# A change to a kernel

A Trainium2 kernel in raw Bass. Each change is traced through the code before it is run; then its result is given, and at the end why.

## The inputs

From the reference program:

~~~python
kernel_name = 'mk_audio_tower_d1_tok_audfeat512_r4_549df8'
~~~

The reference program's inputs, by name, type and shape:

~~~text
x: float32 [32, 1024, 48]
L0_tok_chan_w: float32 [64, 8]
L0_tok_chan_b: float32 [64, 8]
L0_tok_conv_w: float32 [128, 512, 8]
L0_tok_marker: float32 [128]
L0_attn_qkv_w: float32 [384, 128]
L0_attn_qkv_b: float32 [384]
L0_attn_out_w: float32 [128, 128]
L0_attn_out_b: float32 [128]
L0_ffn_Wg: float32 [128, 8]
L0_ffn_bg: float32 [8]
L0_ffn_W1: float32 [8, 128, 128]
L0_ffn_b1: float32 [8, 128]
L0_ffn_W2: float32 [8, 128, 128]
L0_ffn_b2: float32 [8, 128]
~~~

## The kernel

This version passes the check below. Parts that the changes do not touch are left out, as marked.

~~~python
from contextlib import ExitStack
import numpy as np
import concourse.bass as bass
from concourse import mybir
ALU = mybir.AluOpType
ACT = mybir.ActivationFunctionType
F32 = mybir.dt.float32
F32R = mybir.dt.float32r
I32 = mybir.dt.int32
AX = mybir.AxisListType
P = 128
BATCH, T_RAW, CHANS = 32, 1024, 48
PATCH, PER_CHAN, MAX_CHANS = 8, 8, 64
TOKENS = T_RAW // PATCH
HID = 128
HEADS, HD = 8, 16
EXPERTS = 8
KCH = PATCH * CHANS // P
GB = 4
GROUPS = BATCH // GB
GT = GB * TOKENS
TILES = BATCH + 1
MT = BATCH
# ... lines 24 to 29 stand in the diff
    for name, n in (("wg", EXPERTS), ("pe", HID), ("cos", TOKENS), ("sin", TOKENS), ("ident", P), ("headmask", HEADS),
                    ("headrows", P), ("rank", EXPERTS), ("cw", KCH * PER_CHAN), ("cb", KCH * PER_CHAN),
                    ("marker", HID), ("bias", 5), ("ob", HID), ("bg", EXPERTS),
                    ("b1", EXPERTS), ("parity", 2), ("low_key", 1), ("hide_high", 1),
                    ("row_parity", 2), ("low_row", 1)):
        COLS[name] = (at, n)
        at += n
    return at
NCOLS = _columns()
def audio_tower_kernel(nc, xt, convw, consts, wqkv, wo, w1, w2, b2bd, out):
    parts_dram = nc.dram_tensor("parts_dram", [GROUPS, 2, HEADS, 2, HD, GT], F32).ap()
    km_dram = nc.dram_tensor("km_dram", [HEADS, HD], F32).ap()
    ctx = ExitStack()
    with ctx:
        def sb(name, shape, dt=F32):
            return ctx.enter_context(nc.sbuf_tensor(name, shape, dt))
        def sem(name):
            return ctx.enter_context(nc.semaphore(name))
        cst = sb("cst", [P, NCOLS])
        def const(name):
            at, n = COLS[name]
            return cst[:, at:at + n]
# ... lines 52 to 55 left out
        pe_bias = sb("pe_bias", [P, HID])
        x_sb = sb("x_sb", [P, XSLOTS, KCH, GT])
        h = sb("h", [P, TILES, HID])
        stats = sb("stats", [P, TILES, 6])
# ... lines 60 to 63 left out
        wo_sb = sb("wo_sb", [P, HID])
        ident_r = sb("ident_r", [P, P], F32R)
        ones_head = sb("ones_head", [P, 2, 32])
        xn = sb("xn", [P, 2, GB, HID])
        xnT = sb("xnT", [P, 2, GT])
        xnT_m = sb("xnT_m", [P, 1])
        rope_a = sb("rope_a", [P, 2, GB, TOKENS])
        rope_b = sb("rope_b", [P, 2, GB, TOKENS])
        q32 = sb("q32", [P, GB, TOKENS])
        k_all = sb("k_all", [P, BATCH, TOKENS])
        v_all = sb("v_all", [P, BATCH, HID])
# ... lines 75 to 79 left out
        negmax = sb("negmax", [P, 2, HEADS])
        negm = [sb(f"negm{s}", [P, P], F32R) for s in range(2)]
        probs = sb("probs", [P, 2, HEADS, TOKENS])
# ... lines 83 to 88 stand in the diff
        qm = sb("qm", [P, 2])
        km_pad = sb("km_pad", [P, P])
        km_rows = sb("km_rows", [P, HEADS // 2])
# ... lines 92 to 94 left out
        qm_shift = sb("qm_shift", [P, 2 * 120 + HEADS])
        vm_heads, bv_wide = cbw[:, 0, :], cbw[:, 1, :]
        qm_tiled = cbw[:, 2, :].rearrange("p (a h) -> p a h", h=HEADS)
        vm_row = sb("vm_row", [1, HID])
# ... lines 99 to 101 left out
        mq = sb("mq", [P, 2, 4])
        attT_m = sb("attT_m", [P, BATCH])
        conv_flat = conv_sb[:, :, :, :].rearrange("p a b c -> p (a b c)")
# ... lines 105 to 117 stand in the diff
        gate = x_flat[:, at + TE:at + 2 * TE].rearrange("p (n e) -> p n e", n=TILES)
# ... lines 119 to 125 stand in the diff
            return banks[:, n:n + k, :].rearrange("p a b -> p (a b)")
# ... lines 127 to 130 left out
        x_in = [sem(f"x_in{s}") for s in range(XSLOTS)]
        memsets_done = sem("memsets_done")
        pool_memsets = sem("pool_memsets")
        dve_chain = sem("dve_chain")
# ... lines 135 to 143 left out
        stats_done = sem("stats_done")
# ... lines 145 to 155 left out
        ready = {k: sem(f"{k}_ready") for k in ("xnT", "q", "qp", "k", "kp", "v", "smk", "out")}
        taken = {k: sem(f"{k}_taken") for k in ("xnT", "q", "qp", "k", "kp", "v", "smk", "out")}
# ... lines 158 to 163 left out
        v_kept = sem("v_kept")
# ... lines 165 to 174 left out
        pv_done = sem("pv_done")
        norm_done = sem("norm_done")
        mq_step = sem("mq_step")
        mq_max = sem("mq_max")
        mq_exp = sem("mq_exp")
        mq_norm = sem("mq_norm")
        mq_copied = sem("mq_copied")
        mq_att = sem("mq_att")
        x2n_done = sem("x2n_done")
        x2t_ready = sem("x2t_ready")
        x2t_taken = sem("x2t_taken")
        x2_kept = sem("x2_kept")
        logits_ready = sem("logits_ready")
        logits_taken = sem("logits_taken")
        gap_done = sem("gap_done")
        gap_exp = sem("gap_exp")
        gate_done = sem("gate_done")
        wgrp_done = sem("wgrp_done")
        wT_ready = sem("wT_ready")
        wT_taken = sem("wT_taken")
        b2_ready = sem("b2_ready")
# ... lines 196 to 204 left out
        def groups(eng, step):
            step(0, 0)
            with eng.Fori(1, GROUPS - 4, 2) as g:
                step(g, 1)
# ... lines 209 to 214 stand in the diff
            sp.dma_start(conv_sb[:, :, :, :], convw).then_inc(conv_in, 16)
            for g in range(XSLOTS):
                sp.dma_start(x_sb[:, g, :, :], xt[g]).then_inc(x_in[g], 16)
            sp.dma_start(wqkv_sb[:, :, :], wqkv).then_inc(weights_in, 16)
            sp.dma_start(wo_sb[:, :], wo).then_inc(weights_in, 16)
            for g in range(XSLOTS, GROUPS):
                sp.wait_ge(tok_done, g - XSLOTS + 1)
                sp.dma_start(x_sb[:, g - XSLOTS, :, :], xt[g]).then_inc(x_in[g - XSLOTS], 16)
# ... lines 223 to 246 left out
            def hold(signal, value):
                sp.wait_ge(signal, value)
                if not isinstance(value, int):
                    sp.sem_inc(sp_held, 1)
# ... lines 251 to 294 left out
        def _(pool):
            def hold(signal, value):
                pool.wait_ge(signal, value)
                if not isinstance(value, int):
                    pool.sem_inc(pool_held, 1)
            for s in range(2):
                pool.memset(q_stack[s][:, :, :, :].bitcast(F32), 0.0).then_inc(pool_memsets, 1)
            def stage_a(g, s, first):
# ... lines 303 to 308 left out
                for which, halves in ((0, ("q", "qp")), (1, ("k", "kp"))):
# ... lines 310 to 324 left out
                    pool.tensor_tensor(lo, x32, hi, ALU.subtract).then_inc(done, 1)
                if not isinstance(g, int) or g >= 1:
                    keep_v(g - 1, 1 - s)
            def keep_v(g, s):
                hold(taken["v"], g + 1)
                pool.tensor_copy(v_all[:, bass.ds(g * GB, GB), :], v_fix[:, s]).then_inc(v_kept, 1)
# ... lines 331 to 335 left out
            keep_v(GROUPS - 1, 1)
# ... lines 337 to 362 stand in the diff
            def take_v(g, s):
                act.wait_ge(ready["v"], g + 1)
                if not isinstance(g, int) or g >= 2:
                    act.wait_ge(v_kept, g - 1)
                nc.scalar.copy(v_fix[:, s], bank(7).rearrange("p (b n) -> p b n", b=GB)).then_inc(taken["v"], 1)
            def take_smk(g):
                act.wait_ge(ready["smk"], g + 1)
                nc.scalar.copy(smk_sb[:, bass.ds(g * GB, GB), :], bank(7).rearrange("p (b n) -> p b n", b=GB)[:, :, 0:HEADS]
                               ).then_inc(taken["smk"], 1)
            def exps(n, b, late):
                act.wait_ge(scored, n + 1)
                if late:
                    act.wait_ge(pv_done, n - 1)
# ... lines 376 to 379 left out
                at, _ = COLS["hide_high"]
                nc.scalar.activation(pmk_hid[:, b % 2, :], mk, ACT.Exp, bias=cst[:, at:at + 1],
                                     scale=SCALE).then_inc(exp_done, 1)
            def step(g, s):
                static = isinstance(g, int)
                for b in range(GB):
                    exps(g * GB + b, b, not static or g * GB + b >= 2)
                    if b == 0 and not (static and g + 2 >= GROUPS):
                        take_xnT(g + 2, s)
                    if b == 0 and not (static and g + 1 >= GROUPS):
# ... lines 390 to 449 stand in the diff
            links = [0]
            def link(ins):
                links[0] += 1
                ins.then_inc(dve_chain, 1)
                dve.wait_ge(dve_chain, links[0])
            v.memset(ones[:, :], 1.0).then_inc(h_done, 1)
            v.memset(km_pad[:, :], 0.0).then_inc(taken["out"], 1)
            v.memset(qm_shift[:, :], 0.0).then_inc(h_done, 1)
# ... lines 458 to 468 left out
            for table, acc in (("cb", cbw), ("cw", weff)):
                at, _ = COLS[table]
                for d in range(PER_CHAN):
                    for j in range(KCH):
# ... lines 473 to 476 left out
                        else:
                            ins = v.scalar_tensor_tensor(out=acc[:, j, :], in0=conv_sb[:, j, d, :], scalar=w,
# ... lines 479 to 503 left out
            def layernorm_scales(first, n):
                tiles = bass.ds(first, n)
                me, se, mo, so = (stats[:, tiles, c] for c in (1, 2, 4, 5))
                t = [ln_tmp[:, c, 0:n] for c in range(5)]
                y = rstd[:, tiles]
                v.tensor_tensor(t[0], me, mo, ALU.add)
                v.tensor_tensor(t[1], me, mo, ALU.subtract)
                link(v.tensor_tensor(t[2], se, so, ALU.add))
                link(v.tensor_tensor(t[3], t[1], t[1], ALU.mult))
                link(v.scalar_tensor_tensor(out=t[1], in0=t[3], scalar=float(HID) / 4, in1=t[2],
                                            op0=ALU.mult, op1=ALU.add))
# ... lines 515 to 521 stand in the diff
                    link(v.scalar_tensor_tensor(out=y, in0=t[2], scalar=1.5, in1=y,
                                                op0=ALU.add, op1=ALU.mult))
                link(v.scalar_tensor_tensor(out=shift[:, tiles], in0=t[0], scalar=-0.5, in1=y,
                                            op0=ALU.mult, op1=ALU.mult))
            dve.wait_ge(stats_done, GROUPS)
            layernorm_scales(0, TILES)
            def normalize(dst, n):
                return v.tensor_scalar(dst, h[:, bass.ds(n, 1), :].rearrange("p a n -> p (a n)"),
                                       rstd[:, bass.ds(n, 1)], shift[:, bass.ds(n, 1)], ALU.mult, ALU.add)
            normalize(xn[:, 1, 0, :], MT).then_inc(setup_xn, 1)
            dve.wait_ge(setup_ready, 1)
            v.tensor_copy(xnT_m[:, :], bank(3)[:, 0:1]).then_inc(setup_taken, 1)
            bias_at, _ = COLS["bias"]
# ... lines 535 to 544 left out
            v.tensor_scalar(qm_shift[:, 120:120 + HEADS], const("headmask"), qm[:, 0:1], None, ALU.mult)
# ... lines 546 to 617 left out
            def stack_km():
                dve.wait_ge(km_in, 8 * 16)
                low, _ = COLS["low_row"]
                at, _ = COLS["row_parity"]
# ... lines 622 to 635 left out
                take(name, 1)
# ... lines 637 to 642 stand in the diff
                ahead = not (static and g + 2 >= GROUPS)
                last = static and g == GROUPS - 1
# ... lines 645 to 647 left out
                split_pmk(n, 0)
# ... lines 649 to 660 stand in the diff
                    negmax_of(n + 4, 0, 1 - s, g + 2, True)
# ... lines 662 to 749 stand in the diff
                    t = h[0:rows, bass.ds(g * GB + b, 1), :].rearrange("p a n -> p (a n)")
                    w = gate[0:rows, bass.ds(g * GB + b, 1), e]
                    ins = v.scalar_tensor_tensor(out=t, in0=bank(2 + e % 2)[0:rows, b * P:b * P + P],
# ... lines 753 to 770 stand in the diff
            pe.wait_ge(memsets_done, 1)
# ... lines 772 to 806 left out
            def project(name, g, s):
# ... lines 808 to 814 left out
                mm(bank(7 if c % 2 == 0 else 6), wqkv_sb[:, c, :], xnT[:, s, :], start=True,
                   stop=True).then_inc(ready[name], 1)
            def project_v(g, s):
                pe.wait_ge(taken["smk"], g + 1)
# ... lines 819 to 821 left out
                ins.then_inc(ready["v"], 1)
            def marker_scores(g):
                pe.wait_ge(taken["k"], g + 1)
                pe.wait_ge(q_split, g + 1)
                for b in range(GB):
# ... lines 827 to 838 stand in the diff
                                 start=(e == 0), stop=(e == 1))
                ins.then_inc(ready["out"], 1)
# ... lines 841 to 871 left out
            def weigh(n, b, s):
# ... lines 873 to 882 left out
                for e in range(2):
                    for r in range(HEADS // 2):
# ... lines 885 to 890 stand in the diff
                return (g - s) * (8 * NQ) + 16 * NQ, (g - s) * (8 * NK) + 16 * NK
# ... lines 892 to 903 left out
            def step(g, s):
                static = isinstance(g, int)
                first = static and g == 0
                ahead = not (static and g + 2 >= GROUPS)
                last = static and g == GROUPS - 1
                n = g * GB
                score(n, 0, s)
                if not first:
                    weigh(n - 1, GB - 1, 1 - s)
                score_max(n + 2, 2, s, None)
                if ahead:
# ... lines 915 to 926 stand in the diff
                    score_max(n + 4, 0, 1 - s, landed(g + 1, 1 - s))
# ... lines 928 to 1001 stand in the diff
                mm(bank(e % 2)[:, 0:cols], w1_sb[:, e, :], x2T[:, bass.ds(g * GT, cols)], start=True,
                   stop=True).then_inc(hid_ready, 1)
            def expert_out(n, e, tiles, rows, late):
# ... lines 1005 to 1007 left out
                for b in range(tiles):
# ... lines 1009 to 1048 stand in the diff
    from concourse import bacc
    from concourse.bass_utils import run_bass_kernel_spmd
# ... lines 1051 to 1057 left out
    def rows(t):
# ... lines 1059 to 1063 left out
    half = HD // 2
# ... lines 1065 to 1076 left out
    bias = np.stack([b[0], b[0][swap], b[1], b[1][swap], b[2]], 1)
# ... lines 1078 to 1105 left out
~~~

## The check

Each version is built for the chip and then run in the instruction-level simulator with its race detector on. The run must end, and the outputs must be finite and agree with the reference within bounds. A version can fail by a data race, a semaphore race, a deadlock, NaN or inf, wrong values, a read of memory that it has not written, or a refusal by the build. The simulator fills memory that was never written with NaN and refuses most reads of bytes that still belong to an earlier tile.

## Change 1, to the kernel above

~~~diff
--- before.py
+++ after.py
@@ -24,6 +24,7 @@
 EPS = 1e-5
 SCALE = HD ** -0.5
 XSLOTS = 4
+EARLY = 5
 COLS = {}
 def _columns():
     at = 0
@@ -83,6 +84,7 @@
         pmk = sb("pmk", [P, 2, TOKENS])
         pmk_hid = sb("pmk_hid", [P, 2, TOKENS], F32R)
         pmk_parts = sb("pmk_parts", [P, 2, TOKENS], F32R)
+        rec = sb("rec", [P, 2, TOKENS])
         attT = sb("attT", [P, 2, GB, 2, TOKENS])
         wo_head = sb("wo_head", [P, 2, HID])
         obias = sb("obias", [P, HID])
@@ -105,13 +107,13 @@
         w1_sb = conv_flat[:, 0:EXPERTS * HID].rearrange("p (e n) -> p e n", e=EXPERTS)
         w2_sb = conv_flat[:, EXPERTS * HID:2 * EXPERTS * HID].rearrange("p (e n) -> p e n", e=EXPERTS)
         b2_sb = conv_flat[:, 2 * EXPERTS * HID:(2 * EXPERTS + GB) * HID].rearrange("p (b n) -> p b n", b=GB)
-        rec = x_sb[:, XSLOTS - 1, 0, 0:2 * TOKENS].rearrange("p (s n) -> p s n", s=2)
         x_flat = x_sb[:, :, :, :].rearrange("p a b c -> p (a b c)")
         x2T = x_flat[:, 0:TILES * P]
-        pmq = x_flat[:, 0:2 * (P + 1)].rearrange("p (a n) -> p a n", a=2)
-        pmm = x_flat[0:1, 7 * P:9 * P].rearrange("p (a n) -> p a n", a=2)
-        pmqT = x_flat[:, 3 * P:5 * P].rearrange("p (a n) -> p a n", a=2)
-        mq_sel = x_flat[:, 5 * P:5 * P + BATCH * HEADS].rearrange("p (b h) -> p b h", b=BATCH)
+        ra, rb = (t[:, :, :, :].rearrange("p a b c -> p (a b c)") for t in (rope_a, rope_b))
+        pmq = ra[:, 0:2 * (P + 1)].rearrange("p (a n) -> p a n", a=2)
+        pmm = ra[0:1, 4 * P:6 * P].rearrange("p (a n) -> p a n", a=2)
+        pmqT = rb[:, 0:2 * P].rearrange("p (a n) -> p a n", a=2)
+        mq_sel = rb[:, 2 * P:2 * P + BATCH * HEADS].rearrange("p (b h) -> p b h", b=BATCH)
         TE = TILES * EXPERTS
         at = TILES * P
         logits = x_flat[:, at:at + TE].rearrange("p (n e) -> p n e", n=TILES)
@@ -119,7 +121,7 @@
         gt = x_flat[:, at + 2 * TE:at + 6 * TE].rearrange("p (a n e) -> p a n e", a=4, n=TILES)
         gs = x_flat[:, at + 6 * TE:at + 7 * TE].rearrange("p (a n) -> p a n", a=8)
         hid = probs[:, :, :, :].rearrange("p a b c -> p a (b c)")[:, :, 0:GT]
-        wgrp = pe_bias[:, 0:2 * GB * EXPERTS].rearrange("p (s n) -> p s n", s=2)
+        wgrp = pe_bias[:, 0:GB * EXPERTS]
         wgrpT = sb("wgrpT", [P, P])
         banks = ctx.enter_context(nc.psum_tensor("banks", [P, 8, 512], F32))
         def bank(n, k=1):
@@ -209,6 +211,20 @@
                 step(g + 1, 0)
             for g in range(GROUPS - 3, GROUPS):
                 step(g, g % 2)
+        def between(steps, g, e):
+            if isinstance(g, int) and g < 3 and e % 3 == 1:
+                step = steps.get(3 * g + e // 3 + 1)
+                if step:
+                    step()
+        def ffn_groups(eng, experts):
+            for g in range(3):
+                experts(g)
+            with eng.Fori(3, GROUPS - 1, 1) as g:
+                experts(g)
+            experts(GROUPS - 1)
+            experts(GROUPS, BATCH)
+        def part(n):
+            return slice(0, EARLY * GB) if n == 0 else slice(EARLY * GB, TILES)
         @block.sync
         def _(sp):
             sp.dma_start(cst[:, :], consts).then_inc(consts_in, 16)
@@ -337,26 +353,39 @@
             def keep(g, s):
                 hold(x2t_taken, g + 1)
                 pool.tensor_copy(x2T[:, bass.ds(g * GT, GT)], xnT[:, s, :]).then_inc(x2_kept, 1)
-            with pool.Fori(0, GROUPS - 1, 2) as g:
+            def regroup(g):
+                if not isinstance(g, int) or g >= 1:
+                    hold(wT_ready, g)
+                pool.tensor_copy(wgrp[:, :].rearrange("p (b e) -> p b e", b=GB),
+                                 gate[:, bass.ds(g * GB, GB), :]).then_inc(wgrp_done, 1)
+            with pool.Fori(0, EARLY - 2, 2) as g:
                 keep(g, 0)
                 keep(g + 1, 1)
+            keep(EARLY - 1, 0)
+            pool.wait_ge(gate_done, 1)
+            regroup(0)
+            regroup(1)
+            for g in range(EARLY, GROUPS):
+                keep(g, g % 2)
+            regroup(2)
+            regroup(3)
             pool.wait_ge(x2t_taken, GROUPS + 1)
             pool.tensor_copy(x2T[:, GROUPS * GT:], xnT[:, 0, 0:P]).then_inc(x2_kept, 1)
-            pool.wait_ge(gate_done, 1)
-            def regroup(g, s):
-                if not isinstance(g, int):
-                    hold(wT_ready, g - 1)
-                pool.tensor_copy(wgrp[:, s, :].rearrange("p (b e) -> p b e", b=GB),
-                                 gate[:, bass.ds(g * GB, GB), :]).then_inc(wgrp_done, 1)
-            regroup(0, 0)
-            regroup(1, 1)
-            with pool.Fori(2, GROUPS - 1, 2) as g:
-                regroup(g, 0)
-                regroup(g + 1, 1)
+            regroup(4)
+            pool.wait_ge(gate_done, 2)
+            with pool.Fori(EARLY, GROUPS, 1) as g:
+                regroup(g)
         @block.scalar
         def _(act):
             act.wait_ge(consts_in, 16)
             nc.scalar.copy(ident_r[:, :], const("ident")).then_inc(ident_r_done, 1)
+            def take_x2(g):
+                s = g % 2
+                act.wait_ge(x2t_ready, g + 1)
+                if g >= 2:
+                    act.wait_ge(x2_kept, g - 1)
+                    act.wait_ge(logits_ready, g - 1)
+                nc.scalar.copy(xnT[:, s, :], bank(6)).then_inc(x2t_taken, 1)
             def take_xnT(g, s):
                 act.wait_ge(ready["xnT"], g + 1)
                 nc.scalar.copy(xnT[:, s, :], bank(6)).then_inc(taken["xnT"], 1)
@@ -390,60 +419,58 @@
                         take_v(g + 1, 1 - s)
                     if b == 3 and not (static and g + 2 >= GROUPS):
                         take_smk(g + 2)
+                    if static and g == GROUPS - 2 and b in (1, 2):
+                        take_x2(b - 1)
+                    if static and g == GROUPS - 1 and b < 3:
+                        take_x2(b + 2)
             take_xnT(0, 0)
             take_smk(0)
             take_v(0, 0)
             take_xnT(1, 1)
             take_smk(1)
             groups(act, step)
-            for half in range(2):
-                act.wait_ge(mq_max, half + 1)
-                nc.scalar.activation(pmq[:, half, :], bank(6 + half)[:, 0:P + 1], ACT.Exp,
-                                     bias=mq[:, half, 1:2], scale=SCALE,
-                                     accum_out=mq[:, half, 2:3]).then_inc(mq_exp, 1)
-            def take_x2(g, s):
-                act.wait_ge(x2t_ready, g + 1)
-                if not isinstance(g, int) or g >= 2:
-                    act.wait_ge(x2_kept, g - 1)
-                    act.wait_ge(logits_ready, g - 1)
-                nc.scalar.copy(xnT[:, s, :], bank(s)).then_inc(x2t_taken, 1)
-            take_x2(0, 0)
-            take_x2(1, 1)
-            with act.Fori(2, GROUPS - 1, 2) as g:
-                take_x2(g, 0)
-                take_x2(g + 1, 1)
-            act.wait_ge(x2t_ready, GROUPS + 1)
-            act.wait_ge(x2_kept, GROUPS - 1)
-            act.wait_ge(logits_ready, GROUPS - 1)
-            nc.scalar.copy(xnT[:, 0, 0:P], bank(0)[:, 0:P]).then_inc(x2t_taken, 1)
-            act.wait_ge(gap_done, 1)
-            nc.scalar.activation(gs[:, 3, :], gs[:, 2, :], ACT.Exp).then_inc(gap_exp, 1)
+            def gap_weight(n):
+                act.wait_ge(gap_done, n + 1)
+                t = part(n)
+                nc.scalar.activation(gs[:, 3, t], gs[:, 2, t], ACT.Exp).then_inc(gap_exp, 1)
+            gap_weight(0)
+            def marker_softmax():
+                act.wait_ge(mq_max, 2)
+                for half in range(2):
+                    nc.scalar.activation(pmq[:, half, :], bank(7)[:, 256 * half:256 * half + P + 1], ACT.Exp,
+                                         bias=mq[:, half, 1:2], scale=SCALE,
+                                         accum_out=mq[:, half, 2:3]).then_inc(mq_exp, 1)
+            def take_last_x2():
+                act.wait_ge(x2t_ready, GROUPS + 1)
+                act.wait_ge(x2_kept, GROUPS - 1)
+                act.wait_ge(logits_ready, GROUPS - 1)
+                nc.scalar.copy(xnT[:, 0, 0:P], bank(6)[:, 0:P]).then_inc(x2t_taken, 1)
+            BETWEEN = {
+                1: lambda: (take_x2(5), marker_softmax()), 2: lambda: take_x2(6), 3: lambda: take_x2(7),
+                7: take_last_x2, 9: lambda: gap_weight(1),
+            }
             def gelu(n, e, cols, late):
                 act.wait_ge(hid_ready, n + 1)
                 if late:
                     act.wait_ge(y_ready, n - 1)
+                else:
+                    act.wait_ge(pv_done, BATCH)
                 at, _ = COLS["b1"]
                 nc.scalar.activation(hid[:, e % 2, 0:cols], bank(e % 2)[:, 0:cols], ACT.Gelu,
                                      bias=cst[:, at + e:at + e + 1]).then_inc(gelu_done, 1)
-            def experts(g, first=False):
+            def experts(g, cols=GT):
+                static = isinstance(g, int)
+                rows = GB * EXPERTS if cols == GT else EXPERTS
                 for e in range(EXPERTS):
-                    gelu(g * EXPERTS + e, e, GT, not first or e >= 2)
+                    gelu(g * EXPERTS + e, e, cols, not static or g >= 1 or e >= 2)
                     if e == 1:
                         act.wait_ge(wT_ready, g + 1)
-                        if not first:
+                        if not static or g >= 1:
                             act.wait_ge(b2_ready, g)
-                        nc.scalar.copy(wgrpT[0:GB * EXPERTS, :],
-                                       bank(5)[0:GB * EXPERTS, 0:P]).then_inc(wT_taken, 1)
-            experts(0, True)
-            with act.Fori(1, GROUPS, 1) as g:
-                experts(g)
-            for e in range(EXPERTS):
-                gelu(GROUPS * EXPERTS + e, e, BATCH, True)
-                if e == 1:
-                    act.wait_ge(wT_ready, GROUPS + 1)
-                    act.wait_ge(b2_ready, GROUPS)
-                    nc.scalar.copy(wgrpT[0:EXPERTS, 0:BATCH],
-                                   bank(5)[0:EXPERTS, 0:BATCH]).then_inc(wT_taken, 1)
+                        nc.scalar.copy(wgrpT[0:rows, 0:min(cols, P)],
+                                       bank(5)[0:rows, 0:min(cols, P)]).then_inc(wT_taken, 1)
+                    between(BETWEEN, g, e)
+            ffn_groups(act, experts)
         @block.vector
         def _(dve):
             v = nc.vector
@@ -515,7 +542,7 @@
                 link(v.tensor_scalar(t[4], t[1], 1.0 / HID, EPS, ALU.mult, ALU.add))
                 link(v.tensor_scalar(y.bitcast(I32), t[4].bitcast(I32), -0.5, float(0x5f3759df),
                                      ALU.mult, ALU.add))
-                for _ in range(4):
+                for _ in range(3):
                     link(v.tensor_tensor(t[1], y, y, ALU.mult))
                     link(v.scalar_tensor_tensor(out=t[2], in0=t[1], scalar=-0.5, in1=t[4],
                                                 op0=ALU.mult, op1=ALU.mult))
@@ -637,6 +664,50 @@
             stack_km()
             negmax_of(0, 0, 0, 1, False)
             negmax_of(1, 1, 0, None, False)
+            def x2(g):
+                s = g % 2
+                if g >= 2:
+                    dve.wait_ge(x2t_ready, g - 1)
+                else:
+                    dve.wait_ge(ready["xnT"], GROUPS)
+                for b in range(GB):
+                    ins = normalize(xn[:, s, b, :], g * GB + b)
+                ins.then_inc(x2n_done, 1)
+            def take_logits(g, n=GB):
+                dve.wait_ge(logits_ready, g + 1)
+                v.tensor_tensor(logits[:, g * GB:g * GB + n, :],
+                                bank(7)[:, 0:n * P].rearrange("p (b e) -> p b e", b=n)[:, :, 0:EXPERTS],
+                                const("bg").rearrange("p (a e) -> p a e", a=1).to_broadcast([P, n, EXPERTS]),
+                                ALU.add).then_inc(logits_taken, 1)
+            def wide(t):
+                n = t.shape[-1]
+                return t.rearrange("p (n a) -> p n a", a=1).to_broadcast([P, n, EXPERTS])
+            def best(scores, top, pick, tmp, t):
+                n = t.stop - t.start
+                rank = const("rank").rearrange("p (a e) -> p a e", a=1).to_broadcast([P, n, EXPERTS])
+                link(v.tensor_reduce(top, scores, AX.X, ALU.max))
+                link(v.tensor_tensor(tmp, scores, wide(top), ALU.is_equal))
+                link(v.tensor_tensor(tmp, tmp, rank, ALU.mult))
+                link(v.tensor_reduce(gs[:, 7, t], tmp, AX.X, ALU.max))
+                link(v.tensor_tensor(pick, tmp, wide(gs[:, 7, t]), ALU.is_equal))
+            def gates_up_to_gap(n):
+                t = part(n)
+                dve.wait_ge(logits_taken, EARLY if n == 0 else GROUPS + 1)
+                best(logits[:, t, :], gs[:, 0, t], gt[:, 0, t], gt[:, 2, t], t)
+                link(v.scalar_tensor_tensor(out=gt[:, 3, t], in0=gt[:, 0, t], scalar=-3.0e38,
+                                            in1=logits[:, t, :], op0=ALU.mult, op1=ALU.add))
+                best(gt[:, 3, t], gs[:, 1, t], gt[:, 1, t], gt[:, 2, t], t)
+                v.tensor_tensor(gs[:, 2, t], gs[:, 1, t], gs[:, 0, t], ALU.subtract).then_inc(gap_done, 1)
+            def gates_from_gap(n):
+                t = part(n)
+                dve.wait_ge(gap_exp, n + 1)
+                link(v.tensor_scalar(gs[:, 4, t], gs[:, 3, t], 1.0, None, ALU.add))
+                link(v.reciprocal(gs[:, 5, t], gs[:, 4, t]))
+                link(v.tensor_tensor(gs[:, 6, t], gs[:, 5, t], gs[:, 3, t], ALU.mult))
+                v.tensor_tensor(gt[:, 2, t], gt[:, 0, t], wide(gs[:, 5, t]), ALU.mult)
+                link(v.tensor_tensor(gt[:, 3, t], gt[:, 1, t], wide(gs[:, 6, t]), ALU.mult))
+                v.tensor_tensor(gate[:, t, :], gt[:, 2, t], gt[:, 3, t], ALU.add).then_inc(gate_done, 1)
+                dve.wait_ge(gate_done, n + 1)
             def dve_step(g, s):
                 static = isinstance(g, int)
                 first = static and g == 0
@@ -649,12 +720,23 @@
                 negmax_of(n + 2, 2, s, None, True)
                 if not (static and g + 3 >= GROUPS):
                     make_xn(g + 3, 1 - s)
+                if static and g == GROUPS - 2:
+                    dve.wait_ge(stats_done, GROUPS + g - 1)
+                    layernorm_scales(0, (g - 1) * GB)
+                    x2(0)
+                    x2(1)
+                if last:
+                    dve.wait_ge(stats_done, GROUPS + g - 1)
+                    layernorm_scales((g - 2) * GB, GB)
                 norm(n, 0, s)
                 split_pmk(n + 1, 1)
                 negmax_of(n + 3, 3, s, None, True)
                 if ahead:
                     take("q", g + 2)
                     take("qp", g + 2)
+                if last:
+                    take_logits(2)
+                    x2(4)
                 norm(n + 1, 1, s)
                 split_pmk(n + 2, 2)
                 if not last:
@@ -662,88 +744,67 @@
                 if ahead:
                     take("k", g + 2)
                     take("kp", g + 2)
+                if static and g == GROUPS - 2:
+                    take_logits(0)
+                    x2(2)
+                if last:
+                    take_logits(3)
+                    x2(5)
                 norm(n + 2, 2, s)
                 split_pmk(n + 3, 3)
                 if not last:
                     negmax_of(n + 5, 1, 1 - s, None, True)
                 if not first:
                     take_out(g - 1)
+                if static and g == GROUPS - 2:
+                    take_logits(1)
+                    x2(3)
+                if last:
+                    take_logits(4)
             groups(dve, dve_step)
             norm(BATCH - 1, 3, 1)
             take_out(GROUPS - 1)
+            gates_up_to_gap(0)
+            dve.wait_ge(mq_step, 2)
             for half in range(2):
-                dve.wait_ge(mq_step, half + 1)
-                link(v.tensor_reduce(mq[:, half, 0:1], bank(6 + half)[:, 0:P + 1], AX.X, ALU.max))
+                link(v.tensor_reduce(mq[:, half, 0:1], bank(7)[:, 256 * half:256 * half + P + 1], AX.X, ALU.max))
                 v.tensor_scalar(mq[:, half, 1:2], mq[:, half, 0:1], -SCALE, None,
                                 ALU.mult).then_inc(mq_max, 1)
-            for half in range(2):
-                dve.wait_ge(mq_exp, half + 1)
-                link(v.reciprocal(mq[:, half, 3:4], mq[:, half, 2:3]))
-                v.tensor_scalar(pmq[:, half, :], pmq[:, half, :], mq[:, half, 3:4], None,
-                                ALU.mult).then_inc(mq_norm, 1)
-            dve.wait_ge(mq_step, 3)
-            v.tensor_copy(pmqT[:, :, :], bank(4)[:, 0:2 * P].rearrange("p (a n) -> p a n", a=2))
-            v.tensor_copy(pmm[:, :, :],
-                          bank(5)[0:1, 0:2 * P].rearrange("p (a n) -> p a n", a=2)).then_inc(mq_copied, 1)
-            dve.wait_ge(mq_step, 4)
-            link(v.tensor_tensor(mq_sel[:, :, :],
-                                 bank(6)[:, 0:BATCH * HEADS].rearrange("p (b h) -> p b h", b=BATCH),
-                                 const("headmask").rearrange("p (a h) -> p a h", a=1)
-                                 .to_broadcast([P, BATCH, HEADS]), ALU.mult))
-            v.tensor_reduce(attT_m[:, :], mq_sel[:, :, :], AX.X, ALU.add).then_inc(mq_att, 1)
-            dve.wait_ge(mq_step, 5)
-            link(v.tensor_tensor(h[0:BATCH, MT, :], bank(7)[0:BATCH, 0:HID], h[0:BATCH, MT, :], ALU.add))
-            link(v.bn_stats(stats[:, MT, :], h[:, MT, :]))
-            dve.wait_ge(stats_done, 2 * GROUPS)
-            layernorm_scales(0, TILES)
-            def x2(g, s):
-                if not isinstance(g, int) or g >= 2:
-                    dve.wait_ge(x2t_ready, g - 1)
-                for b in range(GB):
-                    ins = normalize(xn[:, s, b, :], g * GB + b)
-                ins.then_inc(x2n_done, 1)
-            def take_logits(g, s, n=GB):
-                dve.wait_ge(logits_ready, g + 1)
-                at, _ = COLS["bg"]
-                v.tensor_tensor(logits[:, bass.ds(g * GB, n), :],
-                                bank(2 + s)[:, 0:n * P].rearrange("p (b e) -> p b e", b=n)[:, :, 0:EXPERTS],
-                                const("bg").rearrange("p (a e) -> p a e", a=1).to_broadcast([P, n, EXPERTS]),
-                                ALU.add).then_inc(logits_taken, 1)
-            x2(0, 0)
-            x2(1, 1)
-            take_logits(0, 0)
-            with dve.Fori(1, GROUPS - 2, 2) as g:
-                x2(g + 1, 0)
-                take_logits(g, 1)
-                x2(g + 2, 1)
-                take_logits(g + 1, 0)
-            dve.wait_ge(x2t_ready, GROUPS - 1)
-            normalize(xn[:, 0, 0, :], MT).then_inc(x2n_done, 1)
-            take_logits(GROUPS - 1, 1)
-            take_logits(GROUPS, 0, 1)
-            dve.wait_ge(logits_taken, GROUPS + 1)
-            def wide(t):
-                return t.rearrange("p (n a) -> p n a", a=1).to_broadcast([P, TILES, EXPERTS])
-            rank = const("rank").rearrange("p (a e) -> p a e", a=1).to_broadcast([P, TILES, EXPERTS])
-            def best(scores, top, pick, tmp):
-                link(v.tensor_reduce(top, scores, AX.X, ALU.max))
-                link(v.tensor_tensor(tmp, scores, wide(top), ALU.is_equal))
-                link(v.tensor_tensor(tmp, tmp, rank, ALU.mult))
-                link(v.tensor_reduce(gs[:, 7, :], tmp, AX.X, ALU.max))
-                link(v.tensor_tensor(pick, tmp, wide(gs[:, 7, :]), ALU.is_equal))
-            best(logits[:, :, :], gs[:, 0, :], gt[:, 0], gt[:, 2])
-            link(v.scalar_tensor_tensor(out=gt[:, 3], in0=gt[:, 0], scalar=-3.0e38, in1=logits[:, :, :],
-                                        op0=ALU.mult, op1=ALU.add))
-            best(gt[:, 3], gs[:, 1, :], gt[:, 1], gt[:, 2])
-            v.tensor_tensor(gs[:, 2, :], gs[:, 1, :], gs[:, 0, :], ALU.subtract).then_inc(gap_done, 1)
-            dve.wait_ge(gap_exp, 1)
-            link(v.tensor_scalar(gs[:, 4, :], gs[:, 3, :], 1.0, None, ALU.add))
-            link(v.reciprocal(gs[:, 5, :], gs[:, 4, :]))
-            link(v.tensor_tensor(gs[:, 6, :], gs[:, 5, :], gs[:, 3, :], ALU.mult))
-            v.tensor_tensor(gt[:, 2], gt[:, 0], wide(gs[:, 5, :]), ALU.mult)
-            link(v.tensor_tensor(gt[:, 3], gt[:, 1], wide(gs[:, 6, :]), ALU.mult))
-            v.tensor_tensor(gate[:, :, :], gt[:, 2], gt[:, 3], ALU.add).then_inc(gate_done, 1)
-            dve.wait_ge(gate_done, 1)
+            gates_from_gap(0)
+            def last_scales():
+                dve.wait_ge(stats_done, 2 * GROUPS)
+                layernorm_scales((GROUPS - 2) * GB, 2 * GB)
+                x2(6)
+            def marker_norm():
+                for half in range(2):
+                    dve.wait_ge(mq_exp, half + 1)
+                    link(v.reciprocal(mq[:, half, 3:4], mq[:, half, 2:3]))
+                    v.tensor_scalar(pmq[:, half, :], pmq[:, half, :], mq[:, half, 3:4], None,
+                                    ALU.mult).then_inc(mq_norm, 1)
+            def marker_copy():
+                dve.wait_ge(mq_step, 3)
+                v.tensor_copy(pmqT[:, :, :], bank(6)[:, 0:2 * P].rearrange("p (a n) -> p a n", a=2))
+                v.tensor_copy(pmm[:, :, :],
+                              bank(6)[0:1, 2 * P:4 * P].rearrange("p (a n) -> p a n", a=2)).then_inc(mq_copied, 1)
+            def marker_heads():
+                dve.wait_ge(mq_step, 4)
+                link(v.tensor_tensor(mq_sel[:, :, :],
+                                     bank(7)[:, 0:BATCH * HEADS].rearrange("p (b h) -> p b h", b=BATCH),
+                                     const("headmask").rearrange("p (a h) -> p a h", a=1)
+                                     .to_broadcast([P, BATCH, HEADS]), ALU.mult))
+                v.tensor_reduce(attT_m[:, :], mq_sel[:, :, :], AX.X, ALU.add).then_inc(mq_att, 1)
+            def marker_residual():
+                dve.wait_ge(mq_step, 5)
+                link(v.tensor_tensor(h[0:BATCH, MT, :], bank(6)[0:BATCH, 0:HID], h[0:BATCH, MT, :], ALU.add))
+                link(v.bn_stats(stats[:, MT, :], h[:, MT, :]))
+                layernorm_scales(MT, 1)
+                dve.wait_ge(x2t_ready, GROUPS - 1)
+                normalize(xn[:, 0, 0, :], MT).then_inc(x2n_done, 1)
+            BETWEEN = {
+                1: last_scales, 2: lambda: (take_logits(5), x2(7)), 3: lambda: (take_logits(6), marker_norm()),
+                4: lambda: (take_logits(7), marker_copy()), 5: marker_heads, 6: marker_residual,
+                8: lambda: (take_logits(GROUPS, 1), gates_up_to_gap(1)), 9: lambda: gates_from_gap(1),
+            }
             def add_y(m, e, g, tiles, rows):
                 dve.wait_ge(y_ready, m + 1)
                 for b in range(tiles):
@@ -753,18 +814,18 @@
                                                  scalar=w, in1=t, op0=ALU.mult, op1=ALU.add)
                 ins.then_inc(y_taken, 1)
                 dve.wait_ge(y_taken, m + 1)
-            def add_experts(g, tiles, rows):
+            def add_experts(g, cols=GT):
+                tiles, rows = (GB, P) if cols == GT else (1, BATCH)
                 for e in range(EXPERTS):
                     add_y(g * EXPERTS + e, e, g, tiles, rows)
+                    between(BETWEEN, g, e)
                     if e == 3:
                         dve.wait_ge(b2_ready, g + 1)
                         t = h[0:rows, bass.ds(g * GB, tiles), :]
                         v.tensor_tensor(t, bank(4)[0:rows, 0:tiles * P].rearrange("p (b n) -> p b n", b=tiles),
                                         t, ALU.add).then_inc(b2_taken, 1)
                         dve.wait_ge(b2_taken, g + 1)
-            with dve.Fori(0, GROUPS, 1) as g:
-                add_experts(g, GB, P)
-            add_experts(GROUPS, 1, BATCH)
+            ffn_groups(dve, add_experts)
         @block.tensor
         def _(pe):
             mm = nc.tensor.matmul
@@ -827,12 +888,14 @@
                     ins = mm(bank(7)[:, b * P:(b + 1) * P], q32[:, b, :], km_pad[:, :],
                              start=True, stop=True)
                 ins.then_inc(ready["smk"], 1)
-            def project_out(g, s, last=False):
+            def project_out(g, s, x2_before=0):
                 pe.wait_ge(norm_done, (g + 1) * GB)
-                if not last:
+                if isinstance(g, int) and g == GROUPS - 1:
+                    pe.wait_ge(taken["out"], g + 1)
+                elif x2_before:
+                    pe.wait_ge(x2t_taken, x2_before)
+                else:
                     pe.wait_ge(taken["kp"], g + 4)
-                else:
-                    pe.wait_ge(taken["out"], g + 1)
                 for b in range(GB):
                     for e in range(2):
                         ins = mm(bank(6)[:, b * P:(b + 1) * P], attT[:, s, b, e, :], wo_head[:, e, :],
@@ -885,6 +948,30 @@
                         ins = mm(od[32 * r:32 * r + 32, 256:384], ones_head[:, e, :],
                                  probs[:, b % 2, 2 * r + e, :], start=False, stop=(e == 1))
                 ins.then_inc(pv_done, 1)
+            def x2(g, before=None, count=None):
+                s = g % 2
+                pe.wait_ge(x2n_done, g + 1)
+                if before is not None:
+                    pe.wait_ge(before, count)
+                else:
+                    pe.wait_ge(x2t_taken, g)
+                for b in range(GB):
+                    ins = nc.tensor.transpose(bank(6)[:, b * P:(b + 1) * P], xn[:, s, b, :], ident)
+                ins.then_inc(x2t_ready, 1)
+            wg_at, _ = COLS["wg"]
+            def gate_logits(g, before=None, tiles=GB):
+                s = g % 2
+                pe.wait_ge(x2t_taken, g + 1)
+                if g == 0:
+                    pe.wait_ge(taken["v"], GROUPS)
+                else:
+                    pe.wait_ge(logits_taken, g)
+                if before is not None:
+                    pe.wait_ge(*before)
+                for b in range(tiles):
+                    ins = mm(bank(7)[:, b * P:(b + 1) * P], xnT[:, s, b * P:(b + 1) * P],
+                             cst[:, wg_at:wg_at + P], start=True, stop=True)
+                ins.then_inc(logits_ready, 1)
             def landed(g, s):
                 if isinstance(g, int):
                     return 16 * NQ * (g // 2 + 1), 16 * NK * (g // 2 + 1)
@@ -915,12 +1002,19 @@
                     transposes(g + 2, s)
                 if not last:
                     project_v(g + 1, 1 - s)
+                else:
+                    x2(2, taken["out"], g)
                 score(n + 1, 1, s)
                 weigh(n, 0, s)
                 score_max(n + 3, 3, s, None)
                 if ahead:
                     project("q", g + 2, s)
                     project("qp", g + 2, s)
+                elif not last:
+                    x2(0, taken["out"], g)
+                else:
+                    gate_logits(2)
+                    x2(3)
                 score(n + 2, 2, s)
                 weigh(n + 1, 1, s)
                 if not last:
@@ -928,74 +1022,64 @@
                 if ahead:
                     project("k", g + 2, s)
                     project("kp", g + 2, s)
+                elif not last:
+                    gate_logits(0)
+                    x2(1)
+                else:
+                    gate_logits(3)
+                    x2(4)
                 score(n + 3, 3, s)
                 weigh(n + 2, 2, s)
                 if not last:
                     score_max(n + 5, 1, 1 - s, None)
                 if not first:
-                    project_out(g - 1, 1 - s, not ahead)
+                    project_out(g - 1, 1 - s, {GROUPS - 2: 2, GROUPS - 1: 5}[g] if not ahead else 0)
                 if ahead:
                     marker_scores(g + 2)
+                else:
+                    gate_logits(1 if not last else 4)
             groups(pe, step)
             weigh(BATCH - 1, 3, 1)
-            project_out(GROUPS - 1, 1, True)
-            pe.wait_ge(taken["out"], GROUPS + 1)
+            project_out(GROUPS - 1, 1)
+            pe.wait_ge(logits_taken, EARLY)
             for half in range(2):
+                at = 256 * half
                 for b in range(16):
-                    mm(bank(6 + half)[:, 0:P], qm_shift[:, 120 - HEADS * b:248 - HEADS * b],
+                    mm(bank(7)[:, at:at + P], qm_shift[:, 120 - HEADS * b:248 - HEADS * b],
                        k_all[:, 16 * half + b, :], start=(b == 0), stop=(b == 15))
-                mm(bank(6 + half)[:, P:P + 1], qm_tiled[:, :, :].rearrange("p a h -> p (a h)"), qm[:, 1:2],
+                mm(bank(7)[:, at + P:at + P + 1], qm_tiled[:, :, :].rearrange("p a h -> p (a h)"), qm[:, 1:2],
                    start=True, stop=True).then_inc(mq_step, 1)
-            pe.wait_ge(norm_done, BATCH)
-            for half in range(2):
-                pe.wait_ge(mq_norm, half + 1)
-                nc.tensor.transpose(bank(4)[:, half * P:(half + 1) * P], pmq[:, half, 0:P], ident)
-                ins = mm(bank(5)[0:1, half * P:(half + 1) * P], pmq[:, half, P:P + 1], ident,
-                         start=True, stop=True)
-            ins.then_inc(mq_step, 1)
-            pe.wait_ge(mq_copied, 1)
-            pe.wait_ge(v_kept, GROUPS)
-            mm(bank(6)[:, 0:BATCH * HEADS], vm_row[:, :], pmm[:, :, :].rearrange("p a n -> p (a n)"),
-               start=True, stop=False, skip_group_check=True)
-            for b in range(BATCH):
-                ins = mm(bank(6)[:, b * HEADS:(b + 1) * HEADS], v_all[:, b, :],
-                         pmqT[:, :, :].rearrange("p a n -> p (a n)")[:, b * HEADS:(b + 1) * HEADS],
-                         start=False, stop=(b == BATCH - 1), skip_group_check=True)
-            ins.then_inc(mq_step, 1)
-            pe.wait_ge(mq_att, 1)
-            mm(bank(7)[0:BATCH, 0:HID], attT_m[:, :], wo_sb[:, :], start=True, stop=True).then_inc(mq_step, 1)
-            def x2(g, s):
-                pe.wait_ge(x2n_done, g + 1)
-                if not isinstance(g, int) or g >= 2:
-                    pe.wait_ge(x2t_taken, g - 1)
-                for b in range(GB):
-                    ins = nc.tensor.transpose(bank(s)[:, b * P:(b + 1) * P], xn[:, s, b, :], ident)
-                ins.then_inc(x2t_ready, 1)
-            wg_at, _ = COLS["wg"]
-            def gate_logits(g, s, tiles=GB):
-                pe.wait_ge(x2t_taken, g + 1)
-                if not isinstance(g, int) or g >= 1:
-                    pe.wait_ge(logits_taken, g)
-                for b in range(tiles):
-                    ins = mm(bank(2 + s)[:, b * P:(b + 1) * P], xnT[:, s, b * P:(b + 1) * P],
-                             cst[:, wg_at:wg_at + P], start=True, stop=True)
-                ins.then_inc(logits_ready, 1)
-            x2(0, 0)
-            x2(1, 1)
-            gate_logits(0, 0)
-            with pe.Fori(1, GROUPS - 2, 2) as g:
-                x2(g + 1, 0)
-                gate_logits(g, 1)
-                x2(g + 2, 1)
-                gate_logits(g + 1, 0)
-            pe.wait_ge(x2n_done, GROUPS + 1)
-            pe.wait_ge(x2t_taken, GROUPS - 1)
-            nc.tensor.transpose(bank(0)[:, 0:P], xn[:, 0, 0, :], ident).then_inc(x2t_ready, 1)
-            gate_logits(GROUPS - 1, 1)
-            gate_logits(GROUPS, 0, 1)
+            def marker_transposes():
+                pe.wait_ge(x2t_taken, GROUPS)
+                for half in range(2):
+                    pe.wait_ge(mq_norm, half + 1)
+                    nc.tensor.transpose(bank(6)[:, half * P:(half + 1) * P], pmq[:, half, 0:P], ident)
+                    ins = mm(bank(6)[0:1, (2 + half) * P:(3 + half) * P], pmq[:, half, P:P + 1], ident,
+                             start=True, stop=True)
+                ins.then_inc(mq_step, 1)
+            def marker_values():
+                pe.wait_ge(mq_copied, 1)
+                pe.wait_ge(logits_taken, GROUPS)
+                pe.wait_ge(v_kept, GROUPS)
+                mm(bank(7)[:, 0:BATCH * HEADS], vm_row[:, :], pmm[:, :, :].rearrange("p a n -> p (a n)"),
+                   start=True, stop=False, skip_group_check=True)
+                for b in range(BATCH):
+                    ins = mm(bank(7)[:, b * HEADS:(b + 1) * HEADS], v_all[:, b, :],
+                             pmqT[:, :, :].rearrange("p a n -> p (a n)")[:, b * HEADS:(b + 1) * HEADS],
+                             start=False, stop=(b == BATCH - 1), skip_group_check=True)
+                ins.then_inc(mq_step, 1)
+            def marker_out():
+                pe.wait_ge(mq_att, 1)
+                mm(bank(6)[0:BATCH, 0:HID], attT_m[:, :], wo_sb[:, :], start=True, stop=True).then_inc(mq_step, 1)
+            def last_x2():
+                pe.wait_ge(x2n_done, GROUPS + 1)
+                nc.tensor.transpose(bank(6)[:, 0:P], xn[:, 0, 0, :], ident).then_inc(x2t_ready, 1)
+            BETWEEN = {
+                1: lambda: x2(5, taken["out"], GROUPS + 1), 2: lambda: (gate_logits(5, (mq_exp, 2)), x2(6)),
+                3: lambda: (gate_logits(6), x2(7)), 4: lambda: (gate_logits(7), marker_transposes()),
+                5: marker_values, 6: marker_out, 7: last_x2, 8: lambda: gate_logits(GROUPS, (mq_att, 1), 1),
+            }
             pe.wait_ge(ffn_in, 48)
-            pe.wait_ge(x2_kept, GROUPS + 1)
-            pe.wait_ge(logits_taken, GROUPS + 1)
             def hidden(n, e, g, cols, late):
                 if late:
                     pe.wait_ge(gelu_done, n - 1)
@@ -1009,40 +1093,40 @@
                     ins = mm(bank(2 + e % 2)[0:rows, b * P:(b + 1) * P], hid[:, e % 2, b * P:b * P + rows],
                              w2_sb[:, e, :], start=True, stop=True)
                 ins.then_inc(y_ready, 1)
-            def gates_up(g, s, tiles, rows, late):
+            def gates_up(g, tiles, rows, late):
                 if tiles == GB:
                     pe.wait_ge(wgrp_done, g + 1)
                 if late:
                     pe.wait_ge(wT_taken, g)
-                src = wgrp[:, s, :] if tiles == GB else gate[0:BATCH, MT, :]
+                src = wgrp[:, :] if tiles == GB else gate[0:BATCH, MT, :]
                 idn = ident if tiles == GB else cst[0:BATCH, COLS["ident"][0]:COLS["ident"][0] + BATCH]
                 mm(bank(5)[0:tiles * EXPERTS, 0:rows], src, idn, start=True, stop=True).then_inc(wT_ready, 1)
-            def second_bias(g, s, tiles, rows, late):
+            def second_bias(g, tiles, rows, late):
                 pe.wait_ge(wT_taken, g + 1)
                 if late:
                     pe.wait_ge(b2_taken, g)
                 mm(bank(4)[0:rows, 0:tiles * P], wgrpT[:, 0:rows],
                    b2_sb[:, 0:tiles, :].rearrange("p b n -> p (b n)"), start=True,
                    stop=True).then_inc(b2_ready, 1)
-            def experts(g, s, tiles, rows, cols, first, nexts):
+            def experts(g, cols=GT):
+                tiles, rows = (GB, P) if cols == GT else (1, BATCH)
+                first = isinstance(g, int) and g == 0
                 for e in range(EXPERTS):
                     n = g * EXPERTS + e
                     if e < EXPERTS - 1:
                         hidden(n + 1, e + 1, g, cols, not first or e >= 1)
-                    elif nexts is not None:
-                        hidden(n + 1, 0, g + 1, nexts, True)
+                    elif cols == GT:
+                        pe.wait_ge(x2_kept, g + 2)
+                        hidden(n + 1, 0, g + 1, BATCH if isinstance(g, int) and g == GROUPS - 1 else GT, True)
                     expert_out(n, e, tiles, rows, not first or e >= 2)
                     if e == 0:
-                        gates_up(g, s, tiles, rows, not first)
+                        gates_up(g, tiles, rows, not first)
                     if e == 2:
-                        second_bias(g, s, tiles, rows, not first)
+                        second_bias(g, tiles, rows, not first)
+                    between(BETWEEN, g, e)
+            pe.wait_ge(x2_kept, 1)
             hidden(0, 0, 0, GT, False)
-            experts(0, 0, GB, P, GT, True, GT)
-            with pe.Fori(1, GROUPS - 2, 2) as g:
-                experts(g, 1, GB, P, GT, False, GT)
-                experts(g + 1, 0, GB, P, GT, False, GT)
-            experts(GROUPS - 1, 1, GB, P, GT, False, BATCH)
-            experts(GROUPS, 0, 1, BATCH, BATCH, False, None)
+            ffn_groups(pe, experts)
 def columns():
     return COLS
 def kernel(**inputs):
~~~

### Trace

1. Hunks, in order.
   - `EARLY = 5`.
   - `rec` gets its own tensor of 2*128*4 = 1024 bytes.
   - `pmq`/`pmm` move to `rope_a`, `pmqT`/`mq_sel` to `rope_b`; `wgrp` drops to one slot.
   - New `between`, `ffn_groups`, `part`.
   - Pool: `keep` and `regroup` interleaved.
   - ACT: `take_x2` from bank 6 in steps 6 and 7, split gap exp, marker softmax from bank 7.
   - DVE: three Newton rounds, partial `layernorm_scales`, `x2`/`take_logits` inside steps 6 and 7, gates in two parts, marker work in `BETWEEN`.
   - PE: x2 in bank 6, logits in bank 7, marker work in banks 6 and 7, FFN waits rewritten.

2. Shapes. `rope_a` holds 2*4*128 = 1024 elements: `pmq` 0..257, `pmm` 512..767. In `rope_b`, `pmqT` is 0..255 and `mq_sel` 256..511. No overlap. x_sb holds 4*3*512 = 6144; x2T ends at 4224 and `gs` at 4224+7*264 = 6072. The added 1 KiB is small; the full total cannot be formed from the printed lines.

3. Loop bounds. Old `Fori(1, GROUPS, 1)` followed by a separate group 8 shows an exclusive end. So `Fori(0, 3, 2)` gives 0 and 2, keeps 0..3, then `keep(4, 0)`; `Fori(3, 7, 1)` gives 3..6, then 7 and 8. `between` fires at e = 1, 4, 7 of groups 0..2: indices 1..9. No linked instruction of `BETWEEN` sits in a Fori.

4. Statistics. At g=6 DVE waits `stats_done` 13, that is `take_out(0..4)`: tiles 0..19, matching `(g - 1) * GB` = 20. At g=7 it waits 14: tiles 20..23. `last_scales` waits 16: tiles 24..31. MT is linked through bn_stats and then scaled. Does overwriting rstd hurt an attention xn? The last `make_xn` is group 7 at step 4. Already consumed. Three Newton rounds from a 3.4 % seed reach about 5e-6 after two and fp32 rounding after three; values hold.

5. xn and xnT reuse. `x2(0)` waits `ready["xnT"]` 8, so all attention transposes have read xn. ACT writes xnT slot 0 after `x2t_ready` 1; PE issued `project_v(7)` before `x2(0)`, and the Trainium skill says MATMULs complete in program order, so all projections have read xnT. Later trips: `take_x2(2)` needs `x2_kept` 1 and `logits_ready` 1; `take_x2(7)` needs 6 and 6; `take_last_x2` needs 7 and 7, group 6 being slot 0's last user. These cover both readers.

6. Bank 6. `taken["out"]` starts at 1 from the km_pad memset. Step 6: `x2(0, taken["out"], 6)` means `take_out(4)` read the bank; `x2(1)` waits `x2t_taken` 1; `project_out(5)` waits 2. Step 7: `x2(2)` waits 7 (`take_out(5)`), x2(3) and x2(4) wait 3 and 4, `project_out(6)` waits 5. `project_out(7)` waits 8, `x2(5)` waits 9. The dict lookup runs only for g = 6 and 7. Every writer follows the previous reader.

7. Bank 7. `gate_logits(0)` waits `taken["v"]` 8, after which nothing else projects there. Logits 1..4 wait `logits_taken` 1..4. The marker scores wait 5. `gate_logits(5)` waits `mq_exp` 2; DVE's reads precede `mq_max` 2, which ACT waited. Values wait `logits_taken` 8, and `gate_logits(8)` waits `mq_att`, which follows the linked PSUM read. In the scores, could half 1's start destroy half 0? It clears bits, not data, and half 0 has finished accumulating. Harmless.

8. Deadlock in step 6. PE x2(0) needs DVE's x2(0), placed before `norm(n, 0)`; ACT takes it at b=1 after `exps(n+1)`, whose score PE issues straight after x2(0). `gate_logits(0)` precedes PE x2(1), and DVE `take_logits(0)` comes before `norm(n+2)`; PE needs no later norm to reach that gate. In step 7, ACT takes 2, 3, 4 at b=0, 1, 2, each x2 issued before the next score ACT needs; DVE `take_logits(2)` and `(3)` wait on gates already ahead in PE order. Progress exists, subject to the unprinted waits within `score`.

9. Deadlock in the FFN.
   - Index 1: PE x2(5) waits for `take_out(7)`; ACT then takes it.
   - Index 2: PE logits 5, then x2(6) from DVE `last_scales`.
   - Index 3: ACT `take_x2(7)` needs `x2_kept` 6. Pool's `keep(5)` follows `regroup(1)`, which needs `wT_ready` 1 from PE at g=0, e=0. Satisfied.
   - Indices 4..6: `mq_norm`, `mq_copied`, `mq_att` each come from the DVE slot before.
   - Index 7: `x2n_done` 9 from DVE index 6.
   - Indices 8, 9: logits 8, gap, exp, gate 2.
   
   `regroup(2)` needs `wT_ready` 2 (g=1) and serves g=2; `regroup(4)` needs 4 and serves g=4. Pool's `x2t_taken` 9 arrives at g=2, e=1, before group 3 requires `regroup(3)`, itself issued earlier. No cycle.

10. Gates. Part 0 covers tiles 0..19 after five logits; `regroup(4)` ends at 19. Part 1 covers 20..32 after nine. Pool waits `gate_done` 2 before group 5; PE's direct `gate[0:BATCH, MT, :]` read is ordered through `wgrp_done` 8. The single wgrp slot is protected by `hold(wT_ready, g)`. Hidden group g+1 waits `x2_kept` g+2, exactly its slice; the last waits 9.

11. Aliased bytes. Is rope memory still read when ACT writes pmq? `mq_max` follows PE scores over all k_all, produced by Pool's last rope work; the precise PE wait is left out. hid over probs: the first two gelus now wait `pv_done` BATCH, replacing the order the old serial x2 phase supplied. Banks 0..5 follow `norm_done` 32 in `project_out(7)`. DVE's marker `normalize` waits `x2t_ready` 7, so slot 0 was transposed. h of group 0 changes only after its x2; groups 6, 7 and MT are normalized before their own expert additions.

12. PE `last_x2` writes bank 6 with only `x2n_done` 9: DVE's bank read was linked before that increment. Ordered.

13. No fault found. The riskiest access is x2 sharing bank 6 with `project_out`, closed by `pe.wait_ge(x2t_taken, x2_before)` and the `taken["out"]` counts. Residual doubt lies in left-out lines. The forecast is that the version should pass.

Verdict before the run: it passes the check (chance of passing: 83 in 100).

### Result

The version passed the check.

## Why change 1 passed

A near version failed with a data race:

~~~text
PsumBankConflict: PSUM bank conflict (core 0): DVE READ(banks) and the earlier PE WRITE(banks) both use PSUM bank 7, partitions 0-31, and nothing orders them: the earlier instruction is PE instruction #1746 and engine DVE is only synchronized with PE instructions through #1729.
Prior Instruction I-4521 :  PE Matmult out=[dt.float32@banks_set+3968:[[4096, 128], [1, 1]]] in=[dt.float32@qm_set+1:[[2, 128], [1, 1]], dt.float32@cbw_set+256:[[384, 128], [1, 128]]] start_tensor_calc=True stop_tensor_calc=True tile_size=(128, 128) tile_position=(0, 0)  update:S[mq_step]++1
[cut]
~~~

From that version to this one:

~~~diff
--- before.py
+++ after.py
@@ -436,6 +436,6 @@
             gap_weight(0)
             def marker_softmax():
+                act.wait_ge(mq_max, 2)
                 for half in range(2):
-                    act.wait_ge(mq_max, half + 1)
                     nc.scalar.activation(pmq[:, half, :], bank(7)[:, 256 * half:256 * half + P + 1], ACT.Exp,
                                          bias=mq[:, half, 1:2], scale=SCALE,
@@ -766,6 +766,6 @@
             take_out(GROUPS - 1)
             gates_up_to_gap(0)
+            dve.wait_ge(mq_step, 2)
             for half in range(2):
-                dve.wait_ge(mq_step, half + 1)
                 link(v.tensor_reduce(mq[:, half, 0:1], bank(7)[:, 256 * half:256 * half + P + 1], AX.X, ALU.max))
                 v.tensor_scalar(mq[:, half, 1:2], mq[:, half, 0:1], -SCALE, None,
~~~

The tightest place is bank 7 during the marker softmax. Before the change each half had `bank(6 + half)`; now both sit in bank 7 at columns `256 * half`. Disjoint columns do not help: the Trainium skill's page on PSUM says to guard by bank and quadrant, not by address.

The near version let DVE reduce half 0 after `dve.wait_ge(mq_step, half + 1)`, that is at 1, while PE still wrote half 1. The message fits. DVE is synchronized through #1729 and the conflicting write is #1746, 17 later: half 1's 16 score matmuls and its closing one. Its address 3968 is 7*512 + 256 + 128, the column `at + P` of half 1. The DVE read is likely half 0's `tensor_reduce`, which the message does not name.

`dve.wait_ge(mq_step, 2)` puts every marker-score write before DVE's first read. The second moved line, `act.wait_ge(mq_max, 2)`, keeps ACT's read of half 0 from overlapping DVE's reduce of half 1; that pair was not run separately. `gate_logits(5, (mq_exp, 2))` then holds PE off until both activations are done.

The decisive waits are in the code, the bank rule is on the skill page, and the message confirms the PE and DVE pair.

On a chip. No chip run of this version is shown, and a pass in the simulator leaves that open.

The trace in hindsight. Step 7 came nearest: it covers ACT against DVE through `mq_max` 2 and PE against ACT through `mq_exp` 2. For half 1's writes it asks only about cleared bits. It never asks whether DVE reads half 0 meanwhile, and never names `dve.wait_ge(mq_step, 2)`, the line that the near run shows to be needed.

Step 8 is false: "`exps(n+1)`, whose score PE issues straight after x2(0)". In step 6 PE issues `score(n + 1, 1, s)` before `x2(0, taken["out"], g)`; the next score is `score(n + 2, 2, s)`. Its claim of progress survives.

Steps 2, 8 and 11 leave parts to unprinted lines: the space total, the waits in `score`, and PE's wait on k_all. The pass settles the waits for the simulator only.

To carry over. When two PSUM results that had a bank each are packed into one bank and share a quadrant, check that the first reader waits for the last write to the bank, or that the later write waits for that reader, and that readers on different engines are ordered among themselves, even where their columns are disjoint.
